# A change to a kernel

A Trainium2 kernel in raw Bass. Each change is traced through the code before it is run; then its result is given, and at the end why.

## The inputs

The reference program's inputs, by name, type and shape:

~~~text
L0_attn_x: float32 [8, 1024, 256]
L0_attn_w_down_q: float32 [128, 256]
L0_attn_w_down_kv: float32 [128, 256]
L0_attn_w_up_q: float32 [1024, 128]
L0_attn_w_up_k: float32 [1024, 128]
L0_attn_w_up_v: float32 [1024, 128]
L0_attn_w_out: float32 [256, 1024]
L0_attn_ln_scale: float32 [256]
L0_attn_ln_bias: float32 [256]
L0_ffn_gate_W: float32 [256, 8]
L0_ffn_W1: float32 [8, 256, 128]
L0_ffn_b1: float32 [8, 128]
L0_ffn_W2: float32 [8, 128, 256]
L0_ffn_b2: float32 [8, 256]
L0_ffn_Ws1: float32 [256, 128]
L0_ffn_bs1: float32 [128]
L0_ffn_Ws2: float32 [128, 256]
L0_ffn_bs2: float32 [256]
L0_ffn_route_scale: float32 []
~~~

## The kernel

This version passes the check below. Parts that the changes do not touch are left out, as marked.

~~~python
import concourse.bass as bass
from concourse import mybir
from contextlib import ExitStack
class Once:
    def __init__(self, eng):
        self.eng, self.seen = eng, {}
    def wait_ge(self, sem, value):
        if self.seen.get(sem.name, 0) < value:
            self.eng.wait_ge(sem, value)
            self.seen[sem.name] = value
class Signal:
    def __init__(self, sem, by=1, begun=0):
        self.sem, self.by, self.at, self.n = sem, by, {}, begun
    def expect(self, keys):
        for key in keys:
            self.n += self.by
            self.at[key if isinstance(key, tuple) else (key,)] = self.n
        return self
    def __call__(self, *key):
        return self.sem, self.at[key]
    def past(self, *key):
        return self.sem, self.at.get(key, 0)
class Banks:
    def __init__(self, n, uses):
        self.of = {use: i % n for i, use in enumerate(uses)}
        self.before = {use: uses[i - n] if i >= n else None for i, use in enumerate(uses)}
def macaron_kernel(nc, a, out):
    fp32, fp32r, bf16 = mybir.dt.float32, mybir.dt.float32r, mybir.dt.bfloat16
    ALU, ACT, AX = mybir.AluOpType, mybir.ActivationFunctionType, mybir.AxisListType
    NB, S, D = 8, 1024, 256
    T = S // 128
    E, H = 8, 128
    NE = E + 1
    G = 2 * E + 1
    GK = 32 + G
    GF0 = 64
    NP = 8
    GP = 2
    NPT = 6
    NAT = 4
    NH = 4
    NX = 3
    EPS = 1e-5
    SCALE = 0.125
    BIG = 3.0e38
    LAG = 3
    AHEAD = 3
    def rows(x, b):
        return x[b * S:(b + 1) * S, :].rearrange("(i p) d -> p i d", p=128)
    x1 = nc.dram_tensor("x1", [NB * S, D], fp32, kind="Internal").ap()
    x2 = nc.dram_tensor("x2", [NB * S, D], fp32, kind="Internal").ap()
    ctx = ExitStack()
    X0 = ctx.enter_context(nc.sbuf_tensor("X0", [128, T, D], fp32))
    Y0 = ctx.enter_context(nc.sbuf_tensor("Y0", [128, T, D], fp32))
    XS = ctx.enter_context(nc.sbuf_tensor("XS", [128, T, D], fp32))
    ident = ctx.enter_context(nc.sbuf_tensor("ident", [128, 128], fp32))
    lns = ctx.enter_context(nc.sbuf_tensor("lns", [128, 4], fp32))
    WD = [ctx.enter_context(nc.sbuf_tensor(x, [128, 2 * 128], fp32)) for x in ("WDq", "WDkv")]
    WU = [ctx.enter_context(nc.sbuf_tensor(x, [128, S], fp32)) for x in ("WQ", "WK")]
    gWp = ctx.enter_context(nc.sbuf_tensor("gWp", [128, 2, 128], fp32r))
    b2s = ctx.enter_context(nc.sbuf_tensor("b2s", [GK, D], fp32r))
    sel, desc = (ctx.enter_context(nc.sbuf_tensor(x, [n, E], fp32)) for x, n in (("sel", 2 * E), ("desc", 128)))
    rsc, b1 = (ctx.enter_context(nc.sbuf_tensor(x, [128, n], fp32)) for x, n in (("rsc", 1), ("b1", NE)))
    ahead = Signal(ctx.enter_context(nc.semaphore("ahead")), 16).expect(range(5))
    def once():
        return [("stats", i) for i in range(4)] + [("spread", 0), None, None] + [("norm", i) for i in range(4)]
    counts = {}
    def ffn(tag, src, dst, second, held):
        with ExitStack() as local:
            def sb(name, shape, dt):
                return local.enter_context(nc.sbuf_tensor(tag + name, shape, dt))
            def sig(name, by=1):
                before = counts.get(name)
                counts[name] = now = Signal(before.sem if before else ctx.enter_context(nc.semaphore("f" + name)), by,
                                            before.n if before else 0)
                return now
            W2h, W2l = sb("W2h", [128, NE * D], fp32r), sb("W2l", [128, NE * D], fp32r)
            W1h, W1l = sb("W1h", [128, NE, 2, H], fp32r), sb("W1l", [128, NE, 2, H], fp32r)
            gWf = sb("gWf", [128, 2 * E], fp32)
            LT = sb("LT", [2 * E, S], fp32)
            GB = [sb(f"GB{i}", [128, E, 512], fp32) for i in range(2)]
            W1f, W2f = (g[:, :, :].rearrange("p e n -> p (e n)")[:, 0:NE * 2 * H] for g in GB)
            b2f = sb("b2f", [GK, D], fp32)
            XB = [X0, XS, sb("XB2", [128, T, D], fp32)]
            XH = [sb(f"XH{i}", [128, 2, S], fp32r) for i in range(2)]
            XL = [sb(f"XL{i}", [128, 2, S], fp32r) for i in range(2)]
            ST, MV, RS = sb("ST", [128, T, 6], fp32), sb("MV", [128, T, 2], fp32), sb("RS", [128, T], fp32)
            HALF = sb("HALF", [128, T], fp32)
            EG, SC = sb("EG", [128, T * E], fp32), sb("SC", [128, T, E], fp32)
# ... lines 90 to 92 left out
            DN, WA, WB = sb("DN", [128, T], fp32), sb("WA", [128, T], fp32), sb("WB", [128, T], fp32)
            GF = sb("GF", [128, T, E], fp32)
            G2 = sb("G2", [128, T, GF0 + E], fp32r)
            GT = [sb(f"GT{i}", [GK, S], fp32r) for i in range(2)]
            GR = [sb(f"GR{i}", [GF0 + E, S], fp32) for i in range(2)]
            GD = [nc.dram_tensor(f"{tag}GD{i}", [E, S], fp32, kind="Internal").ap() for i in range(2)]
            HB = [sb(f"HB{i}", [128, 512], fp32) for i in range(NH)]
            GF32 = [sb(f"GF32{i}", [128, 512], fp32) for i in range(NH)]
            GH = [sb(f"GH{i}", [128, 512], fp32r) for i in range(NH)]
            GL = [sb(f"GL{i}", [128, 512], fp32r) for i in range(NH)]
            PO = local.enter_context(nc.psum_tensor(tag + "PO", [128, 1024], fp32))
            PS = [local.enter_context(nc.psum_tensor(f"{tag}PS{i}", [128, 512], fp32)) for i in range(2)]
            PM = [local.enter_context(nc.psum_tensor(f"{tag}PM{i}", [128, 512], fp32)) for i in range(4)]
            units = [(b, t, e) for b in range(NB) for t in range(2) for e in range(NE)]
            N = len(units)
            last_unit = {b: 18 * b + 17 for b in range(NB)}
            def prepare(b):
                normed = [s and (s[0], b, 0, s[1]) for s in once()] if b or not second else []
                picks = [("pick", b, i) for i in range(8)]
                return (normed + [None] + [("turn", b, t, c) for t in range(2) for c in range(2)] + [None]
                        + [("logit", b, t) for t in range(2)] + [None, ("choose", b)] + picks
                        + [None] * 4 + [("gates", b)])
            def after():
                again = [s and (s[0], NB, r, s[1]) for r in range(2) for s in once()]
                return [None] * (2 * LAG + 2) + [("next", 0), None, None] + again if not second else []
            order, first = [], prepare(0)
# ... lines 119 to 121 left out
            for n in range(N + LAG):
                if n < N:
                    b, t, e = units[n]
                    if t == 0 and e == 0:
                        order += ready
                        ready = prepare(b + 1) if b + 1 < NB else after()
# ... lines 128 to 139 left out
            def named(*names):
                return [step for step in order if step[0] in names]
# ... lines 142 to 149 left out
            dve_w = sig("wd").expect(["w1"])
            stats = sig("stats").expect([s[1:3] for s in named("spread")])
            means = sig("means").expect([s[1:3] for s in named("spread")])
            scales = sig("scales", 2).expect([s[1:3] for s in named("spread")])
            normed = sig("normed").expect([s[1:3] for s in named("norm") if s[3] == 3])
            turned, high, low = (sig(x).expect([s[1:] for s in named("turn")]) for x in ("turned", "high", "low"))
            logits, logit_out = sig("logits").expect(halves), sig("logito").expect(halves)
            lined, sigm, picked = sig("lined").expect(batches), sig("sigm").expect(batches), sig("picked", 26).expect(batches)
            gate_t, gate_out = sig("gatet").expect(halves), sig("gateo", 2).expect(halves)
            landed = [sig(f"gd{t}", 16).expect(batches) for t in range(2)]
            spread = [[sig(f"gb{t}{e}", 16).expect(batches) for e in range(E)] for t in range(2)]
            upped, acted = sig("up").expect(range(N)), sig("acted").expect(range(N))
            gated = sig("gated").expect([n for n in range(N) if units[n][2] < E])
# ... lines 163 to 166 left out
            def gate_ready(n):
                return gated(n) if units[n][2] < E else acted(n)
# ... lines 169 to 172 left out
            def freed(use):
                if use[0] == "turn":
                    return low(*use[1:])
                if use[0] == "up":
                    return acted(use[1])
                if use[0] == "logit":
                    return logit_out(*use[1:])
                if use[0] == "choose":
                    return sigm(use[1])
                return gate_out(use[1], use[2])
            def tensor(pe):
                def take(ring, use):
                    if ring.before[use]:
                        pe.wait_ge(*freed(ring.before[use]))
                    return ring.of[use]
                for step in order:
# ... lines 189 to 239 left out
                    elif name == "down":
# ... lines 241 to 245 left out
                        for i in range(4):
                            o, tok = PO[:, i * D:(i + 1) * D], slice(i * 128, (i + 1) * 128)
                            if n and e == 0 and i % 2 == 0:
                                before = units[n - 1]
                                pe.wait_ge(*added(before[0], before[1], i // 2))
                            pe.eng.matmul(o, GH[n % NH][:, tok], W2h[:, cols], start=e == 0 and i % 2 == 0, stop=False,
                                          skip_group_check=True)
                            pe.eng.matmul(o, GH[n % NH][:, tok], W2l[:, cols], start=False, stop=False, skip_group_check=True)
# ... lines 254 to 319 left out
            def vector(dve):
                def then(ins):
                    ins.then_inc(picked.sem)
                    then.done += 1
                    dve.wait_ge(picked.sem, then.done)
                then.done = picked(0)[1] - 26
                def wide_of(x):
                    return x[:, :].unsqueeze(2).broadcast_to([128, T, E])
                descending = desc[:, :].unsqueeze(1).broadcast_to([128, T, E])
                for step in order:
# ... lines 330 to 335 left out
                    elif name in ("stats", "spread", "norm"):
                        _, b, r, i = step
                        X = Y0 if r else X0 if b == NB else XB[b % NX]
                        if name == "stats":
                            if b == NB:
                                dve.wait_ge(*(normed(NB, 0) if r else fetched(0)))
# ... lines 342 to 345 left out
                            if i == 3:
                                ins.then_inc(stats.sem)
                        elif name == "spread":
                            dve.wait_ge(*stats(b, r))
                            for k in range(T):
                                ins = dve.eng.bn_aggr(MV[:, k, :], ST[:, k, :])
# ... lines 352 to 414 left out
                    elif name == "gate":
                        n = step[1]
                        b, t, e = units[n]
                        if e < E:
                            dve.wait_ge(*acted(n))
                            dve.wait_ge(*spread[t][e](b))
                            dve.wait_ge(*low_h.past(n - NH))
                            dve.eng.tensor_tensor(GF32[n % NH][:, :], HB[n % NH][:, :], GB[t][:, e, :],
# ... lines 423 to 433 left out
            def gpsimd(pool):
# ... lines 435 to 447 left out
                for step in order:
                    name = step[0]
                    if name == "spread":
                        _, b, r, _ = step
                        pool.wait_ge(*means(b, r))
                        pool.eng.tensor_scalar(RS[:, :], MV[:, :, 1], EPS, None, ALU.add).then_inc(scales.sem)
                        pool.wait_ge(scales.sem, scales(b, r)[1] - 1)
                        pool.eng.tensor_tensor(RS[:, :], RS[:, :], HALF[:, :], ALU.pow).then_inc(scales.sem)
                    elif name == "w2":
                        pool.wait_ge(*act_w("w2"))
                        pool.wait_ge(*seconds("w2"))
                        if not second:
                            pool.eng.tensor_tensor(b2s[32:GK, :], b2f[32:GK, :], b2s[32:GK, :], ALU.subtract).then_inc(pool_w.sem)
                            pool.wait_ge(*pool_w("b2"))
                        pool.eng.tensor_tensor(W2l[:, :], W2f, W2h[:, :], ALU.subtract).then_inc(pool_w.sem)
                        pool.wait_ge(*pool_w("w2"))
                    elif name == "split":
                        n = step[1]
                        pool.wait_ge(*high_h(n))
                        pool.wait_ge(*downed.past(n - NH))
                        pool.eng.tensor_tensor(GL[n % NH][:, :], GF32[n % NH][:, :], GH[n % NH][:, :],
                                               ALU.subtract).then_inc(low_h.sem)
            def sync(sp):
                def load(b):
                    sp.wait_ge(*stored[b % NX].past(b - NX))
                    sp.eng.dma_start(XB[b % NX][:, :, :], rows(src, b)).then_inc(loaded[b % NX].sem, 16)
                if not second:
                    load(0)
                    for x, name in ((ident, "ident"), (gWf, "gate"), (sel, "sel"), (rsc, "rs"), (desc, "desc"), (b1, "b1")):
                        sp.eng.dma_start(x[:, :], a[name]).then_inc(small.sem, 16)
                sp.eng.dma_start(W1f, a["W1"]).then_inc(firsts.sem, 16)
                if not second:
                    sp.eng.dma_start(b2f[:, :], a["b2"]).then_inc(seconds.sem, 16)
                sp.eng.dma_start(W2f, a["W2"]).then_inc(seconds.sem, 16)
                for sem, count in held:
                    sp.wait_ge(sem, count)
                for b in range(1, NX):
                    load(b)
                for step in order:
                    name = step[0]
                    if name == "gates":
                        _, b = step
                        for t in range(2):
                            sl = slice(t * 512, (t + 1) * 512)
                            if b == 0:
                                sp.wait_ge(*(pool_w("w2") if t else dve_w("w1")))
                            sp.wait_ge(gate_out.sem, gate_out(b, t)[1] - 1)
                            for e in range(E):
                                sp.wait_ge(*spread[t][e].past(b - 2))
                            sp.eng.dma_start(GD[b % 2][:, sl], GR[b % 2][GF0:GF0 + E, sl]).then_inc(landed[t].sem, 16)
                        for t in range(2):
                            sl = slice(t * 512, (t + 1) * 512)
                            sp.wait_ge(*landed[t](b))
                            for e in range(E):
                                if b:
                                    sp.wait_ge(*gated(18 * (b - 1) + 9 * t + e))
                                line = GD[b % 2][e:e + 1, sl].broadcast_to([128, 512])
                                sp.eng.dma_start(GB[t][:, e, :], line).then_inc(spread[t][e].sem, 16)
                    elif name == "down":
                        b, t, e = units[step[1]]
                        if t == 1 and e == NE - 1:
                            sp.wait_ge(*added(b, 1, 1))
                            sp.eng.dma_start(rows(dst, b), XB[b % NX][:, :, :]).then_inc(stored[b % NX].sem, 16)
                            if b + NX < NB:
                                load(b + NX)
                    elif name == "next":
                        for x, source in ((lns, "ln"), (WD[0], "wdq"), (WD[1], "wdkv"), (WU[0], "wq"), (WU[1], "wk")):
                            sp.eng.dma_start(x[:, :], a[source]).then_inc(ahead.sem, 16)
                        sp.wait_ge(*stored[0](0))
                        sp.wait_ge(*stored[(NB - 2) % NX](NB - 2))
                        sp.eng.dma_start(X0[:, :, :], rows(dst, 0)).then_inc(fetched.sem, 16)
                for b in range(NB - NX, NB - 1 if not second else NB):
                    sp.wait_ge(*stored[b % NX](b))
            launch(tensor, scalar, vector, gpsimd, sync)
            return [stored[(NB - 1) % NX](NB - 1)]
    def launch(tensor, scalar, vector, gpsimd, sync):
        with nc.Block() as block:
            @block.tensor
            def _(eng):
                tensor(Once(eng))
            @block.scalar
            def _(eng):
                scalar(Once(eng))
            @block.vector
            def _(eng):
                vector(Once(eng))
            @block.gpsimd
            def _(eng):
                gpsimd(Once(eng))
            @block.sync
            def _(eng):
                sync(Once(eng))
    def attention(src, dst, held):
        with ExitStack() as local:
            def sb(name, shape, dt):
                return local.enter_context(nc.sbuf_tensor("at" + name, shape, dt))
            def sig(name, by=1):
                return Signal(ctx.enter_context(nc.semaphore("at" + name)), by)
            WV, WO = sb("WV", [128, S], fp32), sb("WO", [128, NP * D], fp32)
            COS, SIN = sb("COS", [128, S], fp32), sb("SIN", [128, S], fp32)
            ones = sb("ones", [128, 64], fp32)
            XB, Y = [X0, XS], Y0
            ST, MV, RS = sb("ST", [128, T, 6], fp32), sb("MV", [128, T, 2], fp32), sb("RS", [128, T], fp32)
            HALF, NG = sb("HALF", [128, T], fp32), sb("NG", [128, T], fp32)
            A, B = sb("A", [128, 2 * T], fp32), sb("B", [128, 2 * T], fp32)
            C = [[sb(f"CQ{i}", [128, S], fp32), sb(f"CKV{i}", [128, S], fp32)] for i in range(2)]
            HT = sb("HT", [128, 2, 512], fp32)
            U = sb("U", [128, 2, S], fp32)
            R = [sb(f"R{i}", [128, 512], fp32) for i in range(2)]
            VT = [sb(f"VT{i}", [128, 512], fp32) for i in range(2)]
            QH, QL, KH, KL = ([sb(f"{x}{i}", [128, S], fp32r) for i in range(2)] for x in ("QH", "QL", "KH", "KL"))
            SH = [sb(f"SH{t}", [128, 2, 512], fp32) for t in range(2)]
            V = [sb(f"V{i}", [128, T, 128], fp32) for i in range(2)]
            PT = [sb(f"PT{i}", [128, 2, 512], fp32) for i in range(NPT)]
            R, VT = R + [PT[1][:, h, :] for h in range(2)], VT + [PT[2][:, h, :] for h in range(2)]
            ACC = [sb(f"ACC{i}", [128, 2, 512], fp32) for i in range(3)]
            RSUM, RQ = [sb(f"RSUM{i}", [128, S], fp32) for i in range(2)], sb("RQ", [128, 2, 16], fp32)
            RI = sb("RI", [128, 16], fp32)
            RD = [nc.dram_tensor(f"atRD{i}", [2, S], fp32, kind="Internal").ap() for i in range(2)]
            AT = sb("AT", [128, NAT, S], fp32)
            NM = sb("NM", [128, 2, 2, 4, 2], fp32)
            MC, ML = sb("MC", [128, 2, 2, 4], fp32), [sb(f"ML{t}", [8, 128], fp32) for t in range(2)]
            MD = [nc.dram_tensor(f"atMD{i}", [2, 2 * 512], fp32, kind="Internal").ap() for i in range(2)]
            PO = local.enter_context(nc.psum_tensor("atPO", [128, 512], fp32))
            PS = [local.enter_context(nc.psum_tensor(f"atPS{i}", [128, 2, 512], fp32)) for i in range(3)]
            OT = local.enter_context(nc.psum_tensor("atOT", [128, 512], fp32))
            HI = [slice(0, 64), slice(64, 128)]
            NN = NB * NP
            PER = 8
            begin, early, late, end = ((0, 0), {}), ((0, 1), {}), ((1, 0), {}), ((1, 1), {})
            def at(table, m, period, *steps):
                (tick, _), steps_of = table
                steps_of.setdefault(2 * (PER * (m - 1) + period) + tick, []).extend(steps)
            TURNS = [(-21, late), (-20, late), (-17, early), (-17, late), (-9, early), (-9, late), (-8, early), (-8, late)]
            for m in range(NN):
                b, p = divmod(m, NP)
                if p == 0:
                    names = ("turn", "latent")
                    uses = [(name, b, t, i) for t in range(2) for name in names for i in range(2)]
                    if b == 0:
                        uses = [(name, b, t, i) for name in names for t in range(2) for i in range(2)]
                    for (period, table), use in zip(TURNS, uses):
                        at(table if b else early, m, period if b else -7, use)
                    if b:
                        for i in range(4):
                            at(end, m, -40 + i, ("stats", b, i))
                        for k in range(T):
                            at(end, m, -33 + k, ("norm", b, k))
                        at(end, m, -36, ("spread", b))
                for k, (i, t) in enumerate(((0, 0), (1, 0), (1, 1), (0, 1))):
                    at(early, m, k - 6, ("raise", m, i, t))
                    at(end, m, k - 5, ("rotate", m, i, t))
                at(end, m, -1, ("high", m, 1))
                at(early, m, 0, ("high", m, 0))
                at(end, m, 0, ("klow", m))
                at(early, m, 1, ("value", m, 0))
                at(end, m, 1, ("qlow", m))
                at(early, m, 6, ("value", m, 1))
                for t in range(2):
                    at(begin, m, 5 + 4 * t, ("minus", m, t))
                    at(late, m, 5 + 4 * t, ("row", m, t))
                    at(early, m, 6 + 4 * t, ("shift", m, t))
                    at(late, m, 14 + 4 * t, ("sum", m, t))
                if m < NN - 1:
                    at(end, m, 19, ("invert", m))
                    at(end, m, 20, ("inverse", m))
                    at(end, m, 21, ("broadcast", m))
                    at(begin, m, 23, ("divide", m, 0), ("divide", m, 1))
                if p % GP == GP - 1:
                    for u, (period, table) in enumerate([(24, early), (24, late), (27, late), (28, late)]):
                        at(table, m, period, ("outward", m, u))
                if p == NP - 1:
                    for u, period in enumerate((25, 26, 28, 30)):
                        at(end, m, period, ("store", b, u))
                        if b + 2 < NB:
                            at(end, m, period + 3 - u // 2, ("load", b + 2, u))
            at(end, NN - 4, 0, ("next", 0))
            for i in range(4):
                at(end, NN - 4, 3 + i, ("stats", NB, i))
            for k in range(T):
                at(end, NN - 4, 10 + k, ("norm", NB, k))
            at(end, NN - 4, 7, ("spread", NB))
            def tile(name, x):
                n, r = divmod(x, 2 * T)
                return [(name, n, r // T, r % T)] if 0 <= n < NN else []
            def most_of(x):
                n, r = divmod(x + 14, 2 * T)
                return [("most", n, r // 2, r % 2)] if 0 <= n < NN else []
            def others_of(x):
                return [step for (tick, _), table in (begin, early, late, end) if tick == x % 2 for step in table.pop(x, [])]
            order = []
            for x in range(-42, 2 * PER * (NN + 4), 3):
                order += tile("score", x) + most_of(x) + tile("fill", x + 2) + tile("score", x + 1)
                order += others_of(x) + tile("attend", x - 1)
                order += [step for step in tile("gather", x - 1) if step[3] % 4 and step[1:3] + (step[3] // 4,) != (NN - 1, 1, 1)]
                order += most_of(x + 1) + tile("score", x + 2) + most_of(x + 2)
                if x % T == T - 1:
                    order += tile("fill", x + 3) + tile("attend", x) + others_of(x + 1) + tile("fill", x + 4) + tile("attend", x + 1)
                else:
                    order += tile("fill", x + 3) + others_of(x + 1) + tile("fill", x + 4) + tile("attend", x) + tile("attend", x + 1)
                order += [step for i in range(2) for step in tile("gather", x + i)
                          if step[3] % 4 and step[1:3] + (step[3] // 4,) != (NN - 1, 1, 1)] + others_of(x + 2)
            assert not any(table for _, table in (begin, early, late, end))
            def events(*names):
                return [step[1:] for step in order if step[0] in names]
            def filler(j):
                return 2 if j % 4 == 3 else j % 2
            SEQ = {(0, 0): 0, (1, 0): 1, (1, 1): 2, (0, 1): 3}
            def swap_of(n, i, t):
                at_ = SEQ[i, t]
                before = [x for x, y in SEQ.items() if y == (at_ - 2) % 4][0]
                if n == 0:
                    return at_, None
                if n == 1 and at_ < 2:
                    return at_, (0, *[x for x, y in SEQ.items() if y == at_][0])
                return at_ % 2, (n, *before) if at_ >= 2 else (n - 1, *before)
            heads, halves = [(n,) for n in range(NN)], [(n, t) for n in range(NN) for t in range(2)]
            ups, outs = sig("w1", 16).expect(range(2)), sig("w2", 16).expect(range(2))
            loaded = [sig(f"ld{u}", 16).expect(range(1, NB)) for u in range(4)]
            stored = [sig(f"st{u}", 16).expect(range(NB)) for u in range(4)]
            made = sig("made").expect(range(2))
            stats, means = (sig(x).expect(events("spread")) for x in ("stats", "means"))
            scales = sig("scales").expect([(b, k) for b, in events("spread") for k in range(11 if b < NB else 4)])
            normed = sig("normed").expect(events("spread"))
            fetched = sig("fetched", 16).expect(range(1))
            turned, hidden = (sig(x).expect(events("turn")) for x in ("turned", "hidden"))
            latent, latent_out = (sig(x).expect(events("latent")) for x in ("latent", "latento"))
            raised, raw, cosine = (sig(x).expect(events("raise")) for x in ("raised", "raw", "cosine"))
            swapped = [sig(f"swap{k}", 32).expect([s for s in events("raise") if swap_of(*s)[0] == k]) for k in range(4)]
            rotated = sig("rotated").expect(events("rotate"))
            high = sig("high").expect(events("high"))
            qlow, klow = (sig(x).expect(events(x)) for x in ("qlow", "klow"))
            valued, value_out = (sig(x).expect(events("value")) for x in ("valued", "valueo"))
            most, most_out = (sig(x).expect(events("most")) for x in ("most", "mosto"))
            minus = sig("minus").expect(halves)
            row, row_out = sig("row").expect(halves), sig("rowo").expect(halves)
            written = sig("written", 16).expect(halves)
            shift = [sig(f"shift{t}", 16).expect(heads) for t in range(2)]
            filled = [sig(f"filled{i}").expect([s for s in events("fill") if filler(s[2]) == i]) for i in range(3)]
            score, grown = (sig(x).expect(events("score")) for x in ("score", "grown"))
            attended, attend_out = sig("attended").expect(events("attend")), sig("attendo").expect(halves)
            gathered = sig("gathered").expect(events("gather"))
            summed, sum_out = sig("sum").expect(halves), sig("sumo").expect(halves)
            columns, inverse, lines = sig("columns", 64).expect(heads), sig("inverse", 2).expect(heads), sig("lines", 32).expect(heads)
            broadcast = sig("broadcast", 32).expect(heads)
            ended = sig("ended").expect([(t, x) for t in range(2) for x in ("inverse", "divided")])
            divided = sig("divided").expect(halves)
            outward, added = (sig(x).expect(events("outward")) for x in ("outward", "added"))
            def group(n):
                return n - n % GP + GP - 1
            def acc(n, t, half):
                return (2 * (2 * n + t) + half) % 3
            def summed_before(n, t, half):
                use = 2 * (2 * n + t) + half - 3
                return summed.past(use // 4, use // 2 % 2)
            def earlier(n, t, j, by):
                k = (2 * n + t) * T + j - by
                return (k // T // 2, k // T % 2, k % T) if k >= 0 else None
            others = [s for s in order if s[0] in ("turn", "latent", "raise", "value", "row", "sum", "outward")]
            first = others[:12]
            assert [s[0] for s in first] == ["turn"] * 4 + ["latent"] * 4 + ["raise"] * 4
            room = {use: PS[i // 2 % 3][:, i % 2, :] for i, use in enumerate(first)}
            other_before = dict(zip(first[6:], first))
            other_before.update(zip(others[13:-4], others[12:]))
            room.update({use: PS[i // 2][:, i % 2, :] for i, use in enumerate(others[-4:])})
            assert others[-4:] == [("outward", NN - 1, u) for u in range(4)]
            def place(use):
                return room.get(use, OT[:, :])
            def buffer(b, t):
                return PT[0] if (b, t) == (0, 1) else HT
            FREED = {"turn": hidden, "latent": latent_out, "raise": cosine, "value": value_out,
                     "row": row_out, "outward": added,
                     "sum": lambda n, t: sum_out(n, t) if n < NN - 1 else ended(t, "inverse")}
            ring = Banks(3, [s for s in order if s[0] in ("score", "most")])
            def tensor(pe):
                def free(use):
                    before = other_before.get(use)
                    if before:
                        pe.wait_ge(*FREED[before[0]](*before[1:]))
                def take(use):
                    before = ring.before[use]
                    if before:
                        pe.wait_ge(*(grown if before[0] == "score" else most_out)(*before[1:]))
                    else:
                        for i in (2 * ring.of[use] + 6, 2 * ring.of[use] + 7):
                            pe.wait_ge(*FREED[first[i][0]](*first[i][1:]))
                    return PS[ring.of[use]]
                for step in order:
                    name = step[0]
                    if name == "turn":
                        _, b, t, c = step
                        free(step)
                        if b:
                            pe.wait_ge(*normed(b))
                        pe.wait_ge(*ahead(4))
                        o = place(step)
                        for i in range(4):
                            ins = pe.eng.transpose(o[:, i * 128:(i + 1) * 128],
                                                   Y[:, 4 * t + i, c * 128:(c + 1) * 128], ident[:, :])
                        ins.then_inc(turned.sem)
                    elif name == "latent":
                        _, b, t, i = step
                        free(step)
                        pe.wait_ge(*hidden(b, t, 1))
                        for c in range(2):
                            ins = pe.eng.matmul(place(step), WD[i][:, c * 128:(c + 1) * 128], buffer(b, t)[:, c, :],
                                                start=c == 0, stop=c == 1)
                        ins.then_inc(latent.sem)
                    elif name == "raise":
                        _, n, i, t = step
                        b, p = divmod(n, NP)
                        free(step)
                        pe.wait_ge(*latent_out(b, 1, 1))
                        pe.wait_ge(*ahead(4))
                        for c in range(2):
                            ins = pe.eng.matmul(place(step)[HI[c], :], WU[i][:, p * 128 + 64 * c:p * 128 + 64 * c + 64],
                                                C[b % 2][i][:, t * 512:(t + 1) * 512], start=True, stop=True)
                        ins.then_inc(raised.sem)
                    elif name == "value":
                        _, n, t = step
                        b, p = divmod(n, NP)
                        free(step)
                        pe.wait_ge(*latent_out(b, 1, 1))
                        pe.wait_ge(*outs(1))
                        for i in range(4):
                            for c in range(2):
                                tok = (4 * t + i) * 128 + 64 * c
                                ins = pe.eng.matmul(OT[HI[c], i * 128:(i + 1) * 128], C[b % 2][1][:, tok:tok + 64],
                                                    WV[:, p * 128:(p + 1) * 128], start=True, stop=True)
                        ins.then_inc(valued.sem)
                    elif name == "most":
                        _, n, q, t = step
                        bank = take(step)
                        pe.wait_ge(*high(n, 1))
                        pe.wait_ge(*high(n, 0))
                        for h in range(2):
                            ins = pe.eng.matmul(bank[:, h, :], QH[n % 2][HI[h], q * 128:(q + 1) * 128],
                                                KH[n % 2][HI[h], t * 512:(t + 1) * 512], start=True, stop=True)
                        ins.then_inc(most.sem)
                    elif name == "row":
                        _, n, t = step
                        free(step)
# ... lines 790 to 792 left out
                    elif name == "score":
# ... lines 794 to 801 left out
                        pairs = ((KL[n % 2], QH[n % 2]), (KH[n % 2], QL[n % 2]), (KH[n % 2], QH[n % 2]))
                        for k, (kk, q) in enumerate(pairs):
                            for h in range(2):
                                ins = pe.eng.matmul(bank[:, h, :], kk[HI[h], keys], q[HI[h], sl], start=False, stop=k == 2,
                                                    skip_group_check=True)
                        ins.then_inc(score.sem)
                    elif name == "attend":
                        _, n, t, j = step
                        pe.wait_ge(*value_out(n, j // 4))
                        if j == 0 and (n or t):
                            pe.wait_ge(*(attend_out(n, 0) if t else attend_out(n - 1, 1)))
                        pe.wait_ge(*grown(n, t, j))
# ... lines 814 to 818 left out
                    elif name == "sum":
                        _, n, t = step
                        free(step)
                        pe.wait_ge(*made(1))
                        if n == NN - 1:
                            pe.wait_ge(*gathered(n, t, 3 if t else T - 1))
                            parts = [ACC[acc(n, t, half)] for half in range(2 - t)]
                            if t:
                                pe.wait_ge(*grown(n, t, T - 1))
                                parts += [PT[((2 * n + t) * T + j) % NPT] for j in range(4, T)]
                            for x, part in enumerate(parts):
                                for h in range(2):
                                    ins = pe.eng.matmul(OT[HI[h], :], ones[:, :], part[:, h, :], start=x == 0, stop=x == len(parts) - 1)
# ... lines 832 to 840 left out
                    elif name == "outward":
                        _, n, u = step
                        p = n % NP
                        free(step)
                        if n < NN - 1:
                            pe.wait_ge(*divided(n, u // 2))
                        else:
# ... lines 848 to 859 left out
            def scalar(act):
                for step in order:
                    name = step[0]
                    if name == "norm":
                        _, b, k = step
                        X = X0 if b == NB else XB[b % 2]
# ... lines 866 to 893 left out
                    elif name == "row":
# ... lines 895 to 897 left out
                        act.eng.activation(ML[t][:, :], OT[0:8, 0:128], ACT.Copy).then_inc(row_out.sem)
                    elif name == "fill" and filler(step[3]) < 2:
                        _, n, t, j = step
                        before = ring.before[("score", n, t, j)]
# ... lines 902 to 904 left out
                    elif name == "score":
# ... lines 906 to 912 left out
                        act.eng.activation(PT[k % NPT][:, :, :], PS[ring.of[step]][:, :, :], ACT.Exp, scale=SCALE).then_inc(grown.sem)
                    elif name == "attend":
                        _, n, t, j = step
                        if j == T - 1:
# ... lines 917 to 919 left out
                            act.eng.activation(AT[:, n % NAT, t * 512:(t + 1) * 512], PO[:, :], ACT.Copy).then_inc(attend_out.sem)
                    elif name == "sum" and step[1] < NN - 1:
                        _, n, t = step
                        act.wait_ge(*summed(n, t))
                        act.wait_ge(*divided.past(n - 2, t))
                        act.eng.activation(RSUM[n % 2][:, t * 512:(t + 1) * 512], OT[:, :], ACT.Copy).then_inc(sum_out.sem)
            def vector(dve):
                for step in order:
                    name = step[0]
                    if name == "stats":
                        _, b, i = step
                        X = X0 if b == NB else XB[b % 2]
# ... lines 932 to 934 left out
                        if i == 3:
                            ins.then_inc(stats.sem)
                    elif name == "spread":
                        _, b = step
                        dve.wait_ge(*stats(b))
                        dve.wait_ge(*scales.past(b - 1, 10))
                        for k in range(T):
# ... lines 942 to 966 left out
                    elif name == "most":
# ... lines 968 to 970 left out
                        dve.eng.tensor_reduce(NM[:, q // 4, :, q % 4, t], PS[ring.of[step]][:, :, :], AX.X, ALU.max, negate=True).then_inc(most_out.sem)
                    elif name == "fill" and filler(step[3]) == 2:
                        _, n, t, j = step
                        before = ring.before[("score", n, t, j)]
# ... lines 975 to 977 left out
                    elif name == "minus":
# ... lines 979 to 981 left out
                        dve.eng.tensor_reduce(MC[:, t, :, :], NM[:, t, :, :, :], AX.X, ALU.min, negate=False).then_inc(minus.sem)
                    elif name == "sum" and step[1] == NN - 1:
                        _, n, t = step
                        sums, o = (x[:, t * 512:(t + 1) * 512] for x in (RSUM[n % 2], AT[:, n % NAT, :]))
# ... lines 986 to 1009 left out
            def gpsimd(pool):
# ... lines 1011 to 1013 left out
                for step in order:
                    name = step[0]
                    if name == "spread":
                        _, b = step
                        one, two = slice(0, T), slice(T, 2 * T)
                        mean, var = MV[:, :, 0], MV[:, :, 1]
                        def then(k, ins):
                            ins.then_inc(scales.sem)
                            pool.wait_ge(*scales(b, k))
# ... lines 1023 to 1052 left out
                    elif name == "klow":
# ... lines 1054 to 1056 left out
                        pool.eng.tensor_tensor(KL[n % 2][:, :], U[:, 1, :], KH[n % 2][:, :], ALU.subtract).then_inc(klow.sem)
                    elif name == "gather":
                        _, n, t, j = step
                        k = (2 * n + t) * T + j
# ... lines 1061 to 1067 left out
            def sync(sp):
                def load(b, u):
                    some = slice(2 * u, 2 * u + 2)
                    sp.wait_ge(*stored[u].past(b - 2))
                    sp.eng.dma_start(XB[b % 2][:, some, :], rows(src, b)[:, some, :]).then_inc(loaded[u].sem, 16)
                for x, name in ((COS, "cos"), (SIN, "sin")):
                    sp.eng.dma_start(x[:, :], a[name]).then_inc(ups.sem, 16)
                for x, name in ((WV, "wv"), (WO, "wo")):
                    sp.eng.dma_start(x[:, :], a[name]).then_inc(outs.sem, 16)
                for sem, count in held:
                    sp.wait_ge(sem, count)
                for u in range(4):
                    load(1, u)
                for step in order:
                    name = step[0]
# ... lines 1083 to 1123 left out
                    elif name == "store":
# ... lines 1125 to 1127 left out
                        sp.eng.dma_start(rows(dst, b)[:, some, :], XB[b % 2][:, some, :]).then_inc(stored[u].sem, 16)
                    elif name == "load":
                        _, b, u = step
                        load(b, u)
                    elif name == "next":
                        for u in range(4):
# ... lines 1134 to 1136 left out
            return [stored[u](NB - 1) for u in range(4)]
    held = ffn("f1", a["x"], x1, False, [])
    held = attention(x1, x2, held)
    ffn("f2", x2, out, True, held)
def _tables(np):
    inv = 1.0 / 10000.0 ** (np.arange(0, 64, 2, dtype=np.float32) / 64)
    freqs = np.outer(np.arange(1024, dtype=np.float32), inv)
    cos = np.concatenate([np.cos(freqs), np.cos(freqs)], -1)[:, ::2]
    sin = np.concatenate([np.sin(freqs), np.sin(freqs)], -1)[:, ::2]
    dim = np.arange(128) % 64 // 2
    sign = np.where(np.arange(128) % 2 == 0, -1.0, 1.0).astype(np.float32)
    return cos[:, dim].T.astype(np.float32), (sin[:, dim].T * sign[:, None]).astype(np.float32)
def kernel(**inputs):
# ... lines 1150 to 1158 left out
    def chunks(w):
        return w.reshape(-1, 128, w.shape[1]).transpose(1, 0, 2).reshape(128, -1)
# ... lines 1161 to 1187 left out
    for name, x in arrays.items():
        x = np.ascontiguousarray(x)
        maps["in_" + name] = x
        args[name] = nc.dram_tensor("in_" + name, x.shape, _mybir.dt.from_np(x.dtype), kind="ExternalInput").ap()
    out = nc.dram_tensor("out_0", (8192, 256), _mybir.dt.float32, kind="ExternalOutput").ap()
# ... lines 1193 to 1196 left out
~~~

## The check

Each version is built for the chip and then run in the instruction-level simulator with its race detector on. The run must end, and the outputs must be finite and agree with the reference within bounds. A version can fail by a data race, a semaphore race, a deadlock, NaN or inf, wrong values, a read of memory that it has not written, or a refusal by the build. The simulator fills memory that was never written with NaN and refuses most reads of bytes that still belong to an earlier tile.

## Change 1, to the kernel above

~~~diff
--- before.py
+++ after.py
@@ -590,10 +590,10 @@
                         at(table if b else early, m, period if b else -7, use)
                     if b:
                         for i in range(4):
-                            at(end, m, -40 + i, ("stats", b, i))
+                            at(end, m, -35 + i, ("stats", b, i))
                         for k in range(T):
-                            at(end, m, -33 + k, ("norm", b, k))
-                        at(end, m, -36, ("spread", b))
+                            at(end, m, -29 + k, ("norm", b, k))
+                        at(end, m, -31, ("spread", b))
                 for k, (i, t) in enumerate(((0, 0), (1, 0), (1, 1), (0, 1))):
                     at(early, m, k - 6, ("raise", m, i, t))
                     at(end, m, k - 5, ("rotate", m, i, t))
@@ -614,13 +614,13 @@
                     at(end, m, 21, ("broadcast", m))
                     at(begin, m, 23, ("divide", m, 0), ("divide", m, 1))
                 if p % GP == GP - 1:
-                    for u, (period, table) in enumerate([(24, early), (24, late), (27, late), (28, late)]):
+                    for u, (period, table) in enumerate([(24, late), (31, early), (31, late), (32, early)]):
                         at(table, m, period, ("outward", m, u))
                 if p == NP - 1:
-                    for u, period in enumerate((25, 26, 28, 30)):
+                    for u, period in enumerate((27, 31, 32, 32)):
                         at(end, m, period, ("store", b, u))
                         if b + 2 < NB:
-                            at(end, m, period + 3 - u // 2, ("load", b + 2, u))
+                            at(end, m, period + 4, ("load", b + 2, u))
             at(end, NN - 4, 0, ("next", 0))
             for i in range(4):
                 at(end, NN - 4, 3 + i, ("stats", NB, i))
@@ -633,20 +633,20 @@
             def most_of(x):
                 n, r = divmod(x + 14, 2 * T)
                 return [("most", n, r // 2, r % 2)] if 0 <= n < NN else []
+            def gathers(attends):
+                return [("gather",) + s[1:] for s in attends if s[3] % 4 and s[1:3] + (s[3] // 4,) != (NN - 1, 1, 1)]
             def others_of(x):
                 return [step for (tick, _), table in (begin, early, late, end) if tick == x % 2 for step in table.pop(x, [])]
-            order = []
+            order, held = [], []
             for x in range(-42, 2 * PER * (NN + 4), 3):
                 order += tile("score", x) + most_of(x) + tile("fill", x + 2) + tile("score", x + 1)
-                order += others_of(x) + tile("attend", x - 1)
-                order += [step for step in tile("gather", x - 1) if step[3] % 4 and step[1:3] + (step[3] // 4,) != (NN - 1, 1, 1)]
+                order += others_of(x) + held + tile("attend", x - 1)
+                order += gathers(held + tile("attend", x - 1))
                 order += most_of(x + 1) + tile("score", x + 2) + most_of(x + 2)
-                if x % T == T - 1:
-                    order += tile("fill", x + 3) + tile("attend", x) + others_of(x + 1) + tile("fill", x + 4) + tile("attend", x + 1)
-                else:
-                    order += tile("fill", x + 3) + others_of(x + 1) + tile("fill", x + 4) + tile("attend", x) + tile("attend", x + 1)
-                order += [step for i in range(2) for step in tile("gather", x + i)
-                          if step[3] % 4 and step[1:3] + (step[3] // 4,) != (NN - 1, 1, 1)] + others_of(x + 2)
+                now, held = tile("attend", x), tile("attend", x + 1)
+                if x % T < T - 1:
+                    now, held = now + held, []
+                order += tile("fill", x + 3) + others_of(x + 1) + tile("fill", x + 4) + now + gathers(now) + others_of(x + 2)
             assert not any(table for _, table in (begin, early, late, end))
             def events(*names):
                 return [step[1:] for step in order if step[0] in names]
~~~

### Trace

1. The hunks, in order.
 - Hunk 1: `stats`, `spread` and `norm` of batch b move from periods -40.., -36, -33.. to -35.., -31, -29... It touches XB[b % 2] (X0 or XS), ST, MV, Y0, and the signals stats, means, scales, normed.
 - Hunk 2: `outward` moves to (24 late), (31 early), (31 late), (32 early). `store` moves to 27, 31, 32, 32, and `load` to period + 4. It touches OT, AT, XB, DRAM x1 and x2, outward, added, stored[u], loaded[u].
 - Hunk 3: a helper `gathers` is added, `order, held = [], []` replaces `order = []`, and the attend of tick x + 1 can be carried to the next trip in `held`. It touches PO, PT, ACC, the attended and gathered order, and the name `held`.

2. Tick arithmetic. The key is `2 * (PER * (m - 1) + period) + tick`; begin and early have tick 0, late and end have tick 1. The loop starts at -42 in steps of 3; its last x is -42 + 3*376 = 1086, so keys up to 1088 are popped. The largest new key is store(7, 3): m = 63, 2*(496 + 32) + 1 = 1057. The smallest moved key is stats(1, 0): 2*(56 - 35) + 1 = 43. Both lie in range, so `assert not any(table ...)` holds.

3. Do the later loads still precede the earlier-needed statistics? load(b, u) sits at m = 8(b - 2) + 7 = 8b - 9, periods 31, 35, 36, 36. In units of 2 ticks that is 64b - 80 + period, so 64b - 49, -45, -44, -44. stats(b, i) sits at 64b - 8 - 35 + i = 64b - 43 .. -40. Every load is placed before the first stats. The dve wait is in lines left out (932 to 934), but the producing steps come earlier in `order`.

4. Statistics to transposes. stats ends at -32, spread is at -31, norms run -29 to -22 (end), and the first turn is (-21, late). `pe.wait_ge(*normed(b))` therefore waits on steps placed earlier. Y0 is read by the turns of b - 1 until period -9 of m = 8(b - 1) (-7 for b = 1), which is -73 (-71) relative to 8b, well before norm at -29. For b = 7, norms end at 440 - 22 = 418, before stats(NB, 0) at 8*59 + 3 = 475. This part is in order.

5. Outward and stores. For u = 0..3, outward is at 24 late, 31 early, 31 late, 32 early, and store is at 27, 31, 32, 32 (end). Each store follows its outward. The next group is 2 heads later, +16 periods, so its first outward is at 40 relative, after 32. The final four entries of `others` are still outward(63, 0..3), because sum(63, 1) is at 18; both asserts on `others` hold.

6. Can AT be overwritten before the delayed outward reads it? outward(m, u) reads heads m - 1 and m. Slot (m - 1) % 4 is next written by head m + 3, whose attend with t = 0, j = 7 is tick 16(m + 3) + 7. outward(m, 3) has tick 16(m - 1) + 64 = 16(m + 3), so it is issued first by PE. The guarding wait of the copy (917 to 919) is left out and not guessed at; placement at least creates no cycle.

7. `next` at m = 60 has key 2*472 + 1 = 945. The last store from X0, store(6, 3) with m = 55, has 2*(432 + 32) + 1 = 929. The refill of X0 thus still comes after the steps that store it.

8. The carried attend. At a trip with x % 8 == 7, `now` is attend(x) and `held` is attend(x + 1), a j = 0 tile. At the next trip, x' = x + 3, it is issued after score(x'), score(x' + 1) and before `tile("attend", x' - 1)` = attend(x + 2). Order 0, 1 of the new half is kept. The scores run at most x' + 1 = x + 4, three beyond the attend, under NPT = 6. Its wait `attend_out(n, 0)` or `attend_out(n - 1, 1)` is made at attend(x), earlier. Middle trips with x % 8 < 7 set `now + held` and empty `held`, as the old else branch did. `gathers` keeps the old filter, and a j = 0 tile yields no gather, so the order of the gathers is the same.

9. The name `held`. The function is `def attention(src, dst, held):`, and its argument is what `held = ffn("f1", a["x"], x1, False, [])` returned: `[stored[(NB - 1) % NX](NB - 1)]`. The new line `order, held = [], []` is in the body of attention itself, so it rebinds that parameter. Who reads it afterwards? The nested sync does: `for sem, count in held: sp.wait_ge(sem, count)`. It is a closure over the same variable, called from launch after the loop.

10. Value at that time. The last trip has x = 1086, 1086 % 8 = 6, so `now, held = now + held, []`; besides, tile("attend", 1087) gives n = 67 ≥ 64 and is empty. The loop in sync sees an empty list, builds without error, and issues no wait. The wait for f1's last store is gone.

11. Is that wait needed? In f1, `XB = [X0, XS, XB2]` and 7 % 3 = 1, so batch 7 is stored by `sp.eng.dma_start(rows(dst, b), XB[b % NX]...)` out of XS into x1. The end of f1's sync waits `range(NB - NX, NB - 1 if not second else NB)` = 5, 6 only, leaving batch 7 to the caller.

12. What runs next? Attention's sync starts cos, sin, wv, wo, then `load(1, u)` for u = 0..3. There `stored[u].past(-1)` is 0, so `Once` emits nothing. The DMA writes XB[1] = XS, the buffer that the batch 7 store may still be reading.

13. Could sharing the SP queue order them? The Trainium skill's DMA page says that a DMA spreads over up to 16 engines, that nothing orders DMAs across them, and that descriptors on one queue are pipelined; the order available is a wait on the completion semaphore. No printed wait in attention names f1's stored[1]. The store increments that semaphore by 16 with no listener here. A second consequence follows: load(7, u) later reads x1's batch 7 rows, also without a wait on the DMA that wrote them.

14. Could the end of f1's Block cover it? f1's explicit waits for 5 and 6 and the returned batch 7 handle show that the code carries DMA completion by these semaphores; an engine reaching the block's end does not stand for a DMA landing.

15. Weighing. The moved periods and carried attends stay consistent, with some guards unseen. The shadowed `held` removes the sole printed ordering between f1's last store and attention's first load into XS. That is met at the start of attention on every schedule, before any value could be compared. Forecast: a data race on XS (with x1 batch 7 behind it).

Verdict before the run: it fails with a data race (chance of passing: 4 in 100).

### Result

The version passed the check. It also gave the right result on a Trainium2 chip.

## Why change 1 passed

A near version deadlocked:

~~~text
DeadlockException: Deadlock detected!
simulate(): machine quiescent with 8 timeline(s) still parked — deadlock:
  Core 0: DVE waits for SP, SP waits for DVE.
  Core 0: DVE is stuck at I-31350 (BNStats, kernel.py:934): atld1 (Sem158) is 16 and must be >= 32. SP I-40104 (DMACopy, kernel.py:1072) would add 16, but comes 6 instructions after I-40096, where SP is stuck; 5 more instructions would add to it.
  Core 0: SP is stuck at I-40096 (EventSemaphore, just before kernel.py:1090): atraw (Sem176) is 48 and must be >= 49. DVE I-31354 (TensorTensor, kernel.py:952) would add 1, but comes 3 instructions after I-31350, where DVE is stuck; 207 more instructions would add to it.
[cut]
~~~

From that version to this one:

~~~diff
--- before.py
+++ after.py
@@ -591,8 +591,8 @@
                     if b:
                         for i in range(4):
-                            at(end, m, -40 + i, ("stats", b, i))
+                            at(end, m, -35 + i, ("stats", b, i))
                         for k in range(T):
-                            at(end, m, -33 + k, ("norm", b, k))
-                        at(end, m, -36, ("spread", b))
+                            at(end, m, -29 + k, ("norm", b, k))
+                        at(end, m, -31, ("spread", b))
                 for k, (i, t) in enumerate(((0, 0), (1, 0), (1, 1), (0, 1))):
                     at(early, m, k - 6, ("raise", m, i, t))
~~~

The move could most easily have broken at the stats of a refilled batch. Rule from the code: each `stats` step must stand after the `load` step that refills its tile, because SP issues loads in the same `order` that DVE follows and may wait, between the two places, for a later DVE step.

`load(2, 1)` has m = 7: 8·6 + 31 + 4 = 83 (end). In the near version `at(end, m, -40 + i, ("stats", b, i))` puts `stats(2, 1)` at 8·15 - 39 = 81. The first raise of head 12, the 49th overall, stands between them at 88 - 6 = 82.

The message matches. BNStats needs atld1 >= 32, batch 2's load. SP waits earlier for atraw >= 49, which DVE can give only after BNStats. The passing `-35 + i` moves `stats(2, 1)` to 86. For any b the loads stand at 64b - 49, -45, -44, -44 and the stats at 64b - 43 to -40.

The emptied `held` does drop the wait on f1's last store. The race detector accepted that and the chip result was right. A likely reason is that the store and the loads go down SP's queue to the same 16 engines: the DMA page says descriptors on a queue start in order and that a later one's completion implies the earlier one has read. That is weaker than a semaphore wait, and no message names this pair.

The trace in hindsight. Step 13 went wrong, and step 15 built certainty on it. Steps 9 and 10 are correct: `order, held = [], []` empties the list that sync reads. Step 13 then treated the absent wait as a race, quoting that nothing orders DMAs across engines and that descriptors on one queue are pipelined. It did not check whether the store and `load(1, u)` use the same engines, though both cover 128 partitions on SP, nor did it use the same page's statement about earlier reads.

Its second consequence also fails. `load(7, u)` waits on `stored[u].past(5)`; by the DMA page each engine's increment lands after all that engine's earlier writes, f1's batch 7 store included. Step 14 inferred that a block's end does not cover the DMA without a line or page settling it. "On every schedule" in step 15 had no support.

Step 3 had already found the real risk, with correct numbers, and closed it.

To carry over. When loads and their consumers are moved in one shared step list, compare their positions per tile. When a wait between two SP DMAs disappears, check engines, read or write direction, and later full-count waits before calling the race certain.
